# A change to a kernel

A Trainium2 kernel in raw Bass. Each change is traced through the code before it is run; then its result is given, and at the end why.

## The inputs

The reference program's inputs, by name, type and shape:

~~~text
L0_attn_x: float32 [2, 1024, 512]
L0_attn_wq: float32 [512, 512]
L0_attn_bq: float32 [512]
L0_attn_wk: float32 [512, 512]
L0_attn_bk: float32 [512]
L0_attn_wv: float32 [512, 512]
L0_attn_bv: float32 [512]
L0_attn_wo: float32 [512, 512]
L0_attn_bo: float32 [512]
L0_ffn_W_router: float32 [512, 8]
L0_ffn_W_gate: float32 [512, 1376]
L0_ffn_W_up: float32 [512, 1376]
L0_ffn_W_down: float32 [1376, 512]
L0_ffn_sA_gate: float32 [512, 8]
L0_ffn_sB_gate: float32 [8, 1376]
L0_ffn_sA_up: float32 [512, 8]
L0_ffn_sB_up: float32 [8, 1376]
L0_ffn_sA_down: float32 [1376, 8]
L0_ffn_sB_down: float32 [8, 512]
L0_ffn_A_gate: float32 [8, 512, 8]
L0_ffn_B_gate: float32 [8, 8, 1376]
L0_ffn_A_up: float32 [8, 512, 8]
L0_ffn_B_up: float32 [8, 8, 1376]
L0_ffn_A_down: float32 [8, 1376, 8]
L0_ffn_B_down: float32 [8, 8, 512]
L0_ffn_expert_bias: float32 [8]
~~~

## The kernel

This version passes the check below. Parts that the changes do not touch are left out, as marked.

~~~python
import math
from contextlib import ExitStack
import concourse.bass as bass
from concourse import mybir
ALU = mybir.AluOpType
ACT = mybir.ActivationFunctionType
F32 = mybir.dt.float32
F32R = mybir.dt.float32r
P = 128
BATCH, SEQ, D = 2, 1024, 512
TOK = BATCH * SEQ
KD = D // P
TILES = TOK // P
TB = SEQ // P
GT = 4
GN = GT * P
GROUPS = TOK // GN
GB = GROUPS // BATCH
HEADS, DK = 16, 32
# ... lines 20 to 24 left out
DFF = 1376
FC = -(-DFF // P)
# ... lines 27 to 30 left out
UPW = 2 * KD * P
UPB = 2 * 2 * P
UPC = UPW + UPB
DNC = D + ER
DNB = DNC // ER
SHG = P // DK
SHN = -(-FC // SHG)
SH = ER
SL = ER + 2 * R
SH2 = 96
# ... lines 41 to 47 stand in the diff
    "bk": (1, D), "bv": (P, KD, DK), "bo": (1, D), "bq": (P, KD), "a_all": (P, KD, NZ), "ebias": (1, E),
    "ffn_up": (P, FC, UPC), "ffn_dn": (P, FC, DNC), "b_dn": (P, 2, D), "sa_dn": (P, SHN, P), "sb_dn": (P, D),
    "ident": (P, P), "headmask": (P, HC), "headcol": (P, KD, DK), "lomask": (P, 1), "headrow": (P, P), "earlier": (1, E, E), "zmask": (P, 1),
}
def program(nc, dram, out, scr_x, scr_z, scr_att):
    ctx = ExitStack()
    with ctx:
        def sem(name):
            return ctx.enter_context(nc.semaphore(name))
        def sb(name, shape, dt=F32):
            return ctx.enter_context(nc.sbuf_tensor(name, shape, dt))
# ... lines 59 to 66 left out
        bq_c = sb("bq_c", [P, KD])
        nbq = sb("nbq", [P, KD])
        lomask = sb("lomask_sb", [P, 1])
        place = [-(-nc.sbuf_base // 32) * 32]
        def at(name, shape, dt=F32):
            size = 4 * math.prod(shape[1:])
            t = nc.alloc_sbuf_tensor_at(name, shape, dt, offset=place[0])
            place[0] += -(-size // 32) * 32
            assert place[0] <= nc.sbuf_usable_end, (name, place[0])
            return t
# ... lines 77 to 105 stand in the diff
        kcur = at("kcur", [P, BATCH, KD, DK])
        place[0] = m_l_at
        w_raw = at("w_raw", [P, 2, KD, D])
        raw_end = place[0]
        place[0] = end_at
        hmask = at("hmask", [P, HC])
        hrow_raw = at("hrow_raw", [P, P])
# ... lines 113 to 115 left out
        place[0] = base
# ... lines 117 to 128 left out
        place[0] = raw_end
        kexp = at("kexp", [P, D])
        assert place[0] <= qf_at
        place[0] = qf_at
        kf = at("kf", [P, 2, D])
# ... lines 134 to 141 stand in the diff
        krelu = at("krelu", [P, D])
        stats = at("stats", [P, 6])
        mv = at("mv", [P, 2])
# ... lines 145 to 155 left out
        biased = at("biased", [P, E])
        gt = at("gt", [P, E, E])
        eq = at("eq", [P, E, E])
# ... lines 159 to 167 stand in the diff
        x4 = at("x4", [P, 2, GT, 2, KD, P], F32R)
        assert place[0] <= wq_at
        up_h = at("up_h", [P, 2, UPC], F32R)
# ... lines 171 to 176 left out
        place[0] = max(place[0], qf_at)
# ... lines 178 to 184 left out
        zw = at("zw", [P, GN])
        zd1 = at("zd1", [P, GN], F32R)
        zd2 = at("zd2", [P, GN], F32R)
        bank = [ctx.enter_context(nc.psum_tensor(f"bank{i}", [P, 512], F32)) for i in range(2)]
# ... lines 189 to 195 stand in the diff
        ps_q, ps_den, ps_exp, ps_att = [bank[0], bank[1]], bank[2], bank[2:6], [bank[6], bank[7]]
        ps_sh = bank[2:6]
        ps_out, ps_zd, ps_g, ps_u, ps_t = bank[0:4], bank[4], bank[5], bank[6], bank[7]
# ... lines 199 to 204 left out
        dene_done = sem("dene_done")
# ... lines 206 to 215 left out
        kb_done = sem("kb_done")
        kexp_done = sem("kexp_done")
        kf_done = sem("kf_done")
        va_ready = sem("va_ready")
        va_done = sem("va_done")
        vf_done = sem("vf_done")
        vz_ready = sem("vz_ready")
        zraw_done = sem("zraw_done")
# ... lines 224 to 229 left out
        zt_done = sem("zt_done")
        scr_xd = [sem("scr_x_even"), sem("scr_x_odd")]
        scr_zd = sem("scr_zd")
# ... lines 233 to 238 left out
        route_done = sem("route_done")
        krelu_done = sem("krelu_done")
        vare_done = sem("vare_done")
# ... lines 242 to 247 stand in the diff
        kvt_h_done = sem("kvt_h_done")
        kvt_l_done = sem("kvt_l_done")
        m_ready = sem("m_ready")
        m_h_done = sem("m_h_done")
        m_l_done = sem("m_l_done")
        woh_done = sem("woh_done")
        wol_done = sem("wol_done")
        wqh_done = sem("wqh_done")
        wql_done = sem("wql_done")
        hrow_done = sem("hrow_done")
        bdnh_done = sem("bdnh_done")
        zd_ready = sem("zd_ready")
# ... lines 260 to 265 stand in the diff
        qmax_done = sem("qmax_done")
        qexp_done = sem("qexp_done")
        q_done = sem("q_done")
        kcur_done = sem("kcur_done")
        den_ready = sem("den_ready")
        rden_done = sem("rden_done")
        rrh_done = sem("rrh_done")
        rr_done = sem("rr_done")
        exp_ready = sem("exp_ready")
        qn_done = sem("qn_done")
        qnh_done = sem("qnh_done")
        qnl_done = sem("qnl_done")
        att_ready = sem("att_ready")
# ... lines 279 to 286 left out
        upl_done = sem("upl_done")
# ... lines 288 to 308 left out
        def wait(eng, s, value):
            if not isinstance(value, int) or value > 0:
                eng.wait_ge(s, value)
# ... lines 312 to 321 stand in the diff
        def ahead(t, n):
            return not isinstance(t, int) or t + n < TILES
        block = ctx.enter_context(nc.Block())
        @block.sync
        def _(sp):
            def load_x(t, s):
                sp.dma_start(xin[:, s, :], dram["x"][bass.ds(t * P, P), :]).then_inc(xin_in[s], 16)
            load_x(0, 0)
            sp.dma_start(ident[:], dram["ident"]).then_inc(ident_in, 16)
            sp.dma_start(w_raw[:, 0], dram["wkT"]).then_inc(wk_in, 16)
            load_x(1, 1)
            sp.dma_start(w_raw[:, 1], dram["wvT"]).then_inc(wv_in, 16)
# ... lines 334 to 339 stand in the diff
            def store_z(t):
                sp.wait_ge(zt_done, t + 1)
                sp.dma_start(scr_z[:, bass.ds(t, 1)], zt[:].rearrange("p (o k) n -> p o (k n)", o=1).bitcast(F32)
                             ).then_inc(scr_zd, 16)
            def stage1(t, s, more=True):
# ... lines 345 to 348 left out
                sp.dma_start(scr_x[:, bass.ds(t, 1)], xt[:, s:s + 1].rearrange("p o i k n -> p o (i k n)").bitcast(F32)
                             ).then_inc(scr_xd[s], 16)
            stage1(0, 0)
            for dst, name in ((hmask, "headmask"), (hcol, "headcol"), (hrow_raw, "headrow"), (lomask, "lomask"), (bdn_raw, "b_dn"), (sb_dn, "sb_dn")):
                sp.dma_start(dst[:], dram[name]).then_inc(s2_in, 16)
            sp.dma_start(bv_b[:], dram["bv"]).then_inc(s2_in, 16)
            sp.dma_start(bo_b[:], dram["bo"].to_broadcast([P, D])).then_inc(s2_in, 16)
# ... lines 356 to 388 stand in the diff
                             scr_x[:, bass.ds(g * GT, GT)]).then_inc(x4_in, 16)
            def z4_load(g):
                sp.dma_start(z4[:].rearrange("p t k n -> p t (k n)").bitcast(F32), scr_z[:, bass.ds(g * GT, GT)]
                             ).then_inc(z4_in, 16)
            def x3r_load(t, s):
                sp.dma_start(x3r[:, s, :], dram["x"][bass.ds(t * P, P), :]).then_inc(x3r_in[s], 16)
            def att_store(g, more):
                for j in range(GT):
                    t = g * GT + j
                    sp.wait_ge(att_done, t + 1)
                    sp.dma_start(scr_att[bass.ds(t * P, P), :], x3r[:, j, :]).then_inc(att_out, 16)
                if more:
                    sp.wait_ge(att_out, 16 * GT * (g + 1))
# ... lines 402 to 423 stand in the diff
                sp.dma_start(res[:], scr_att[bass.ds(g * GN, GN), :].rearrange("(j p) n -> p j n", p=P)).then_inc(res_in, 16)
            def store(g):
                for j in range(GT):
                    sp.wait_ge(o_done, g * GT + j + 1)
                    sp.dma_start(out[bass.ds((g * GT + j) * P, P), :], res[:, j, :]).then_inc(out_done, 16)
            res_load(0)
            with sp.Fori(0, GROUPS - 1) as g:
                sp.wait_ge(u_ready, g * FC + 1)
# ... lines 432 to 441 left out
        def _(pool):
# ... lines 443 to 454 left out
            tt = nc.gpsimd.tensor_tensor
            def links(t):
                done = 0
# ... lines 458 to 496 left out
            def key_sums(b):
                pool.wait_ge(kvacc_done, (b + 1) * TB // 2 + 1)
                tt(kcur[:, b], hcol[:], kvacc[:, b, :, DK:AUG].to_broadcast([P, KD, DK]), ALU.mult).then_inc(kcur_done, 1)
            pool.wait_ge(s2_in, 16 * STAGE2_LOADS)
            key_sums(0)
# ... lines 502 to 518 stand in the diff
        def _(act):
            def round_to(dst, src):
                return nc.scalar.activation(dst, src, ACT.Copy)
            def tokens_hi(t, s, uses):
                act.wait_ge(xt_ready, t + 1)
                wait(act, scr_xd[s], 16 * uses)
                round_to(xt_h[:, s].rearrange("p k n -> p (k n)"), ps_xt[:]).then_inc(xth_done, 1)
            def lora_out(t):
                act.wait_ge(zt_ready, t + 1)
                act.wait_ge(scr_zd, 16 * (t + 1))
                pst = ps_zt[:, 0:2 * P].rearrange("p (a n) -> p a n", a=2)
                round_to(zt4[:, :, 1], pst)
                round_to(zt4[0:ER, :, 0], pst[0:ER]).then_inc(zhi_done, 1)
            def stage1(t, half, s):
                first = isinstance(t, int) and t == 0
                if ahead(t, 1):
                    tokens_hi(t + 1, 1 - s, half + s)
                act.wait_ge(kb_done, t + 1)
                nc.scalar.activation(krelu[:], kb[:], ACT.Relu, scale=-1.0).then_inc(krelu_done, 1)
                act.wait_ge(krelu_done, t + 1)
                wait(act, kf_done, t)
# ... lines 540 to 549 stand in the diff
                if behind(t, 2):
                    lora_out(t - 2)
            act.sem_inc(scr_zd, 16)
            act.wait_ge(wk_in, 16)
            for k in range(KD):
                round_to(wk_h[:, k], w_raw[:, 0, k]).then_inc(wseth_done, 1)
# ... lines 556 to 558 left out
            for k in range(KD):
                round_to(wv_h[:, k], w_raw[:, 1, k]).then_inc(wseth_done, 1)
            act.wait_ge(a_in, 16)
            round_to(a_h, a_raw[:]).then_inc(wseth_done, 1)
            tiles(act, stage1)
            def kvt_hi(b):
                act.wait_ge(kvt_ready, b + 1)
                wait(act, m_ready, b * KD)
                round_to(kvt_h[:].rearrange("p k n -> p (k n)"), ps_kvt[:]).then_inc(kvt_h_done, 1)
            def m_hi(b, cs):
# ... lines 569 to 580 stand in the diff
                    act.wait_ge(q_ready, n + 1)
# ... lines 582 to 620 stand in the diff
            def split_dn(c, s, through):
                act.wait_ge(d_done, through + 1)
                round_to(dn_h[:, s], dn_raw[:, bass.ds(c, 1), :].rearrange("p o (b n) -> p (o b) n", n=ER)).then_inc(dnh_done, 1)
            def chunk(n, c, s, first=False, last=False, before=None):
# ... lines 625 to 641 left out
            def lora_down_hi(g):
                act.wait_ge(zw_done, g + 1)
                round_to(zd1[:], zw[:])
                round_to(zd2[0:ER, :], zw[0:ER, :]).then_inc(zdh_done, 1)
            def weights_out(g):
                act.wait_ge(wexp_ready, g + 1)
                round_to(wexp[:], ps_t[:]).then_inc(wexp_done, 1)
            def group(g, before=None):
                n = g * FC
# ... lines 651 to 656 stand in the diff
                chunk(n + FC - 1, FC - 1, 0, last=True)
            act.wait_ge(dnm_done, FC)
            act.sem_inc(hidh_done, 1)
            act.wait_ge(qnl_done, GROUPS * KD)
# ... lines 661 to 667 left out
        def _(dve):
            def sub(dst, a, b):
                return nc.vector.tensor_tensor(dst, a, b.bitcast(F32), ALU.subtract)
# ... lines 671 to 691 left out
            def compare(t):
                dve.wait_ge(rden1_done, t + 1)
                nc.vector.reciprocal(score[:], rden1[:]).then_inc(score_done, 1)
                dve.wait_ge(score_done, 2 * t + 1)
                nc.vector.tensor_tensor(biased[:], score[:], eb_b[:], ALU.add).then_inc(score_done, 1)
                dve.wait_ge(score_done, 2 * t + 2)
                other = biased[:].unsqueeze(1).to_broadcast([P, E, E])
                own = biased[:].unsqueeze(2).to_broadcast([P, E, E])
                nc.vector.tensor_tensor(gt[:], other, own, ALU.is_gt)
                nc.vector.tensor_tensor(eq[:], other, own, ALU.is_equal).then_inc(ahead_done, 1)
            def select(t):
                dve.wait_ge(rank_done, t + 1)
                nc.vector.scalar_tensor_tensor(sel[:], rank[:], float(TOP_K), score[:], ALU.is_lt, ALU.mult
                                               ).then_inc(sel_done, 1)
            def lora_weighted(t, s):
                dve.wait_ge(route_done, t + 1)
                wait(dve, zt_ready, t)
                shared = zraw[:, s, 2 * ER:2 * ER + 2 * R].rearrange("p (a o r) -> p a o r", a=2, o=1)
                nc.vector.tensor_scalar(zst[:, :, SH:].rearrange("p a (b c) -> p a b c", c=2 * R)[:, :, 0:3, 0:R],
                                        shared.to_broadcast([P, 2, 3, R]), RSCALE, None, ALU.mult)
                weight = wtok[:, bass.ds(t, 1), :].unsqueeze(3).to_broadcast([P, 1, E, R])
                for a in range(2):
                    last = nc.vector.tensor_tensor(
                        zst[:, a:a + 1, 0:ER].rearrange("p a (e r) -> p a e r", e=E),
                        zraw[:, s, a * ER:(a + 1) * ER].rearrange("p (a e r) -> p a e r", a=1, e=E), weight, ALU.mult)
                last.then_inc(zst_done, 1)
            def lora_lo(t):
                dve.wait_ge(zhi_done, t + 1)
                pst = ps_zt[:, 0:2 * P].rearrange("p (a n) -> p a n", a=2)
                sub(zt4[ER:, :, 0], pst[0:ER], zt4[0:ER, :, 0])
                nc.vector.scalar_tensor_tensor(zt4[ER:, :, 1], zt4[ER:, :, 1].bitcast(F32), zmask[ER:], pst[ER:], ALU.mult, ALU.add
                                               ).then_inc(zt_done, 1)
            def stage1(t, half, s):
                first = isinstance(t, int) and t == 0
                dve.wait_ge(k_ready, t + 1)
                wait(dve, kf_done, t)
                nc.vector.tensor_tensor(kb[:], ps_k[:], bk_b[:], ALU.add).then_inc(kb_done, 1)
# ... lines 729 to 731 left out
                    tokens_lo(t + 1, 1 - s)
                if behind(t, 2):
# ... lines 734 to 743 stand in the diff
                nc.vector.scalar_tensor_tensor(kf[:, s, :], kb[:], 0.0, kexp[:], ALU.max, ALU.add).then_inc(kf_done, 1)
                if isinstance(t, int) and t == TILES - 2:
# ... lines 746 to 748 left out
                dve.wait_ge(vz_ready, t + 1)
                if behind(t, 2):
                    dve.wait_ge(zst_done, t - 1)
# ... lines 752 to 757 stand in the diff
            normalise(0, 0)
            for k in range(KD):
                dve.wait_ge(wseth_done, k + 1)
                sub(wk_l[:, k], w_raw[:, 0, k], wk_h[:, k]).then_inc(wsetl_done, 1)
# ... lines 762 to 764 left out
            for k in range(KD):
                dve.wait_ge(wseth_done, KD + k + 1)
                sub(wv_l[:, k], w_raw[:, 1, k], wv_h[:, k]).then_inc(wsetl_done, 1)
# ... lines 768 to 783 left out
            def kvt_lo(b):
                dve.wait_ge(kvt_h_done, b + 1)
                sub(kvt_l[:].rearrange("p k n -> p (k n)"), ps_kvt[:], kvt_h[:].rearrange("p k n -> p (k n)")
                    ).then_inc(kvt_l_done, 1)
            def m_lo(b, cs):
                for c in cs:
                    dve.wait_ge(m_h_done, b * KD + c + 1)
                    sub(m_l[:, b, c], ps_m[b][c][:], m_h[:, b, c]).then_inc(m_l_done, 1)
# ... lines 792 to 804 stand in the diff
                    dve.wait_ge(att_ready, t + 1)
                    dve.wait_ge(xbo_done, t + 1)
                    nc.vector.tensor_tensor(x3r[:, j, :], x3r[:, j, :], banks[j % 2][:], ALU.add
                                            ).then_inc(att_done, 1)
            def up_rows(c):
                return up_raw[:, bass.ds(c, 1), :].rearrange("p o n -> p (o n)")
            def split_up_w(c, s, nth):
                dve.wait_ge(uph_done, nth)
                return sub(up_l[:, s, :], up_rows(c)[:, 0:UPW], up_h[:, s, 0:UPW])
# ... lines 814 to 818 left out
            def split_up(c, s, nth):
                split_up_w(c, s, nth)
                split_up_b(c, s).then_inc(upl_done, 1)
            def shared_down(g, n=SHG):
                for i in range(n):
                    c = (g - 1) * SHG + i
# ... lines 825 to 888 stand in the diff
                    ).then_inc(dnl_done, 1)
            def chunk(n, c, s, last=False, due=None):
                start = isinstance(n, int) and n == 0
# ... lines 892 to 948 left out
        def _(pe):
# ... lines 950 to 967 left out
            def keys_by_values(t, pair, s):
# ... lines 969 to 979 left out
            def lora_transposed(t):
                pe.wait_ge(zst_done, t + 1)
                wait(pe, zt_done, t)
                for k in range(2):
                    last = nc.tensor.transpose(ps_zt[:, k * P:(k + 1) * P], zst[:, k, :], ident[:])
                last.then_inc(zt_ready, 1)
            def stage1(t, half, s):
                first = isinstance(t, int) and t == 0
# ... lines 988 to 1007 left out
            def keep_busy(dst, n):
                for _ in range(n):
                    nc.tensor.matmul(dst[:, 0:P], ident[:], ident[:], start=True, stop=True)
# ... lines 1011 to 1015 left out
            def kv_transposed(b):
                pe.wait_ge(kvm_done, b + 1)
                wait(pe, kvt_l_done, b)
# ... lines 1019 to 1055 stand in the diff
                wait(pe, qn_done, g * KD)
                for c in range(KD):
                    strip = slice(c * DK, (c + 1) * DK)
                    nc.tensor.matmul(ps_exp[c][:], hrow[strip, :], rr[strip, :], start=True, stop=True).then_inc(exp_ready, 1)
            def attention(g, js, banks=ps_att):
                pe.wait_ge(qnl_done, (g + 1) * KD)
                for j in js:
                    t = g * GT + j
                    if j >= 2:
                        pe.wait_ge(att_done, t - 1)
                    for c in range(KD):
                        rhs = [m[:, bass.ds(g // GB, 1), c, :].rearrange("p o n -> p (o n)") for m in (m_h, m_l)]
# ... lines 1068 to 1092 stand in the diff
                pe.wait_ge(sa_in, 16)
                pe.wait_ge(dn_in, 16 * (cs[-1] + 1))
                pe.wait_ge(qn_done, g * KD)
                for c in cs:
                    strip = slice(c % SHG * DK, (c % SHG + 1) * DK)
                    nc.tensor.matmul(ps_sh[c % SHG][:], sa_dn[strip, c // SHG, :], sb_dn[strip, :],
                                     start=True, stop=True).then_inc(sh_ready, 1)
            def group3(g, more=True):
                queries(g, (1, 2, 3))
                shared_down(g)
                attention(g - 1, (0, 1))
                denominators(g)
                attention(g - 1, (2, 3))
# ... lines 1106 to 1113 stand in the diff
                if isinstance(n, int) and n == 0:
                    free, n = ((qn_done, GROUPS * KD - 1), (att_done, TILES - GT - 2))[a]
                if first:
# ... lines 1117 to 1166 left out
            def group(g, before=None):
# ... lines 1168 to 1195 left out
def kernel(**inputs):
# ... lines 1197 to 1218 left out
    ffn_up = np.zeros((P, FC, UPC), f32)
# ... lines 1220 to 1234 left out
    zmask = np.zeros((P, 1), f32)
# ... lines 1236 to 1238 left out
    lomask = np.zeros((P, 1), f32)
# ... lines 1240 to 1260 left out
    dram, feeds = {}, {}
    for name, shape in INPUTS.items():
        feeds[f"in_{name}"] = np.ascontiguousarray(arrays[name])
        assert feeds[f"in_{name}"].shape == shape
        dram[name] = nc.dram_tensor(f"in_{name}", shape, F32, kind="ExternalInput").ap()
    out = nc.dram_tensor("out_0", (TOK, D), F32, kind="ExternalOutput").ap()
    scr_x = nc.dram_tensor("scr_x", (P, TILES, 2 * KD * P), F32, kind="Internal").ap()
# ... lines 1268 to 1272 left out
~~~

## The check

Each version is built for the chip and then run in the instruction-level simulator with its race detector on. The run must end, and the outputs must be finite and agree with the reference within bounds. A version can fail by a data race, a semaphore race, a deadlock, NaN or inf, wrong values, a read of memory that it has not written, or a refusal by the build. The simulator fills memory that was never written with NaN and refuses most reads of bytes that still belong to an earlier tile. The race detector takes semaphore waits and drains, with what follows from them, as order. Queue order serves between TensorE's matmuls and transposes, except in the row-tile case below; on another engine it does not order a compute instruction's write after an earlier compute instruction's read, whatever the distance. It also counts as data races, when nothing orders them, two engines on one PSUM bank and 32-partition quadrant, reads included; two matmuls from different row tiles of one tiling mode into one bank and quadrant; and two Pool instructions in which different Q7 cores both read or both write the same 16 partitions, the cores being counted from each operand's start partition. A wait on an engine's compute instruction covers its earlier compute instructions. Most reads of SBUF or PSUM bytes last written under another tensor's name are refused, padding included.

## Change 1, to the kernel above

~~~diff
--- before.py
+++ after.py
@@ -41,7 +41,10 @@
 EPS_LN, EPS = 1e-5, 1e-8
 RSCALE = 1.0 / R
 STAGE2_LOADS = 10
-WO_PART = {TILES - KD + k: k for k in range(KD)}
+SPLIT_FROM = TILES - 2 * KD
+WQ_PART = {SPLIT_FROM + k: k for k in range(KD)}
+WO_PART = {SPLIT_FROM + KD + k: k for k in range(KD)}
+WO_CHUNK, X3_CHUNK, WQ_CHUNK = 2, 5, 8
 ROUTE_STEPS = 10
 INPUTS = {
     "x": (TOK, D), "wkT": (P, KD, D), "wvT": (P, KD, D), "wqT": (P, KD, D), "woT": (P, KD, D),
@@ -77,29 +80,39 @@
         up_at = place[0]
         up_raw = at("up_raw", [P, FC, UPC])
         base = place[0]
-        LATE = -(-2 * KD * D // UPC)
-        place[0] = up_at + 4 * (FC - LATE) * UPC
+        place[0] = up_at + 4 * WO_CHUNK * UPC
         wo_h = at("wo_h", [P, KD, D], F32R)
         wo_l = at("wo_l", [P, KD, D], F32R)
+        assert place[0] <= up_at + 4 * X3_CHUNK * UPC
+        place[0] = up_at + 4 * X3_CHUNK * UPC
+        x3a = at("x3a", [P, GT, 2, KD, P], F32R)
+        assert place[0] <= up_at + 4 * WQ_CHUNK * UPC
+        place[0] = up_at + 4 * WQ_CHUNK * UPC
+        wq_h = at("wq_h", [P, KD, D], F32R)
+        wq_l = at("wq_l", [P, KD, D], F32R)
         assert place[0] <= base
         place[0] = base
         x3 = at("x3", [P, GT, 2, KD, P], F32R)
         m_h = at("m_h", [P, BATCH, KD, D], F32R)
         wq_at = place[0]
-        wq_h = at("wq_h", [P, KD, D], F32R)
-        wq_l = at("wq_l", [P, KD, D], F32R)
+        kvt_h = at("kvt_h", [P, KD, P], F32R)
+        kvt_l = at("kvt_l", [P, KD, P], F32R)
+        place[0] = wq_at + 4 * UPC
+        den = at("den", [P, GN])
+        qf_even = at("qf_even", [P, KD, GN])
+        assert place[0] == wq_at + 4 * 2 * KD * D
         qexp = at("qexp", [P, 2, GN])
-        den = qexp[:, 0, :]
         m_l_at = place[0]
         m_l = at("m_l", [P, BATCH, KD, D], F32R)
         hrow = at("hrow", [P, P], F32R)
         sa_dn = at("sa_dn_sb", [P, SHN, P])
         qf_at = place[0]
-        qf = at("qf", [P, KD, GN])
+        qf = [qf_even, at("qf_odd", [P, KD, GN])]
         qn_h = at("qn_h", [P, KD, GN], F32R)
         qn_l = at("qn_l", [P, KD, GN], F32R)
         end_at = place[0]
         rr = at("rr", [P, GN], F32R)
+        x3r_at = place[0]
         x3r = at("x3r", [P, GT, D])
         hcol_at = place[0]
         hcol = at("hcol", [P, KD, DK])
@@ -134,8 +147,6 @@
         vf = at("vf", [P, 2, KD, HC, AUG])
         stage2_at = place[0]
         kvm = at("kvm", [P, BATCH, KD, P])
-        kvt_h = at("kvt_h", [P, KD, P], F32R)
-        kvt_l = at("kvt_l", [P, KD, P], F32R)
         place[0] = stage2_at
         xin = at("xin", [P, 2, D])
         kb = at("kb", [P, D])
@@ -159,9 +170,13 @@
         rank = at("rank", [P, E])
         sel = at("sel", [P, E])
         ssum = at("ssum", [P, 4])
+        zt4_at = place[0]
+        place[0] = x3r_at + 4 * 2 * D
         zst = at("zst", [P, 2, P])
+        zt = at("zt", [P, 2 * 2, P], F32R)
         zmask = at("zmask_sb", [P, 1])
-        zt = at("zt", [P, 2 * 2, P], F32R)
+        assert place[0] <= hcol_at
+        place[0] = zt4_at
         zt4 = zt[:].rearrange("p (a b) n -> p a b n", b=2)
         assert place[0] <= end_at, (place[0], end_at)
         place[0] = base
@@ -189,7 +204,7 @@
         pair = ctx.enter_context(nc.psum_tensor("bank23", [P, 2, 512], F32))
         bank += [pair[:, 0, :], pair[:, 1, :]]
         bank += [ctx.enter_context(nc.psum_tensor(f"bank{i}", [P, 512], F32)) for i in range(4, 8)]
-        ps_kvt, ps_m = bank[7], [[bank[4], bank[5]] * 2, [bank[3], bank[7], bank[6], bank[1]]]
+        ps_kvt, ps_m = bank[7], [[bank[4], bank[5], bank[3], bank[6]], bank[2:6]]
         ps_xt, ps_k, ps_kv, ps_zt = bank[0], bank[1], bank[2], bank[6]
         ps_va, ps_vz = bank[4][:, 0:VA], bank[5][:, 0:P + NZ]
         ps_z = bank[5][:, P:P + NZ]
@@ -242,6 +257,7 @@
         s2_in = sem("s2_in")
         nbq_done = sem("nbq_done")
         up_in = sem("up_in")
+        up_late_in = sem("up_late_in")
         dn_in = sem("dn_in")
         kvm_done = sem("kvm_done")
         kvt_ready = sem("kvt_ready")
@@ -260,6 +276,7 @@
         sa_in = sem("sa_in")
         sh_ready = sem("sh_ready")
         dnm_done = sem("dnm_done")
+        x3a_in = sem("x3a_in")
         x3_in = sem("x3_in")
         q_ready = sem("q_ready")
         qrelu_done = sem("qrelu_done")
@@ -312,10 +329,10 @@
         def tiles(eng, body):
             body(0, 0, 0)
             body(1, 0, 1)
-            with eng.Fori(0, TILES // 2 - 3) as p:
+            with eng.Fori(0, SPLIT_FROM // 2 - 1) as p:
                 body(2 * p + 2, p + 1, 0)
                 body(2 * p + 3, p + 1, 1)
-            for t in range(TILES - 4, TILES):
+            for t in range(SPLIT_FROM, TILES):
                 body(t, t // 2, t % 2)
         def behind(t, n):
             return not isinstance(t, int) or t >= n
@@ -334,6 +351,11 @@
             sp.dma_start(a_raw[:], dram["a_all"]).then_inc(a_in, 16)
             sp.wait_ge(ln_done, 1)
             load_x(2, 0)
+            def x3a_load(j):
+                for s in range(2):
+                    sp.wait_ge(scr_xd[s], 16 * (j + 1))
+                sp.dma_start(x3a[:, bass.ds(j, 1)].rearrange("p t i k n -> p t (i k n)").bitcast(F32), scr_x[:, bass.ds(j, 1)]
+                             ).then_inc(x3a_in, 16)
             def x3_load(g):
                 sp.dma_start(x3[:].rearrange("p t i k n -> p t (i k n)").bitcast(F32), scr_x[:, bass.ds(g * GT, GT)]
                              ).then_inc(x3_in, 16)
@@ -356,33 +378,35 @@
             sp.wait_ge(wsetl_done, 2 * KD)
             sp.dma_start(w_raw[:, 0], dram["woT"]).then_inc(s2_in, 16)
             sp.dma_start(w_raw[:, 1], dram["wqT"]).then_inc(s2_in, 16)
-            def load_up(c):
-                sp.dma_start(up_raw[:, bass.ds(c, 1)], dram["ffn_up"][:, bass.ds(c, 1)]).then_inc(up_in, 16)
+            def load_up(c, done=up_in):
+                sp.dma_start(up_raw[:, bass.ds(c, 1)], dram["ffn_up"][:, bass.ds(c, 1)]).then_inc(done, 16)
             def load_dn(c):
                 sp.dma_start(dn_raw[:, bass.ds(c, 1)], dram["ffn_dn"][:, bass.ds(c, 1)]).then_inc(dn_in, 16)
             stage1(1, 1)
-            with sp.Fori(0, TILES // 2 - 3) as p:
+            with sp.Fori(0, GT) as p:
                 stage1(2 * p + 2, 0)
                 store_z(2 * p)
-                load_up(p)
+                x3a_load(p)
                 load_dn(2 * p)
                 stage1(2 * p + 3, 1)
                 store_z(2 * p + 1)
                 load_dn(2 * p + 1)
-            load_up(TILES // 2 - 3)
-            for c in range(TILES - 6, FC):
-                load_dn(c)
-            for t in range(TILES - 4, TILES):
+            for t in range(2 * GT + 2, TILES):
                 stage1(t, t % 2, more=(t + 3 < TILES))
                 if t < TILES - 1:
                     store_z(t - 2)
+                if t < FC:
+                    load_dn(t - 2)
+                elif t == FC:
+                    load_dn(FC - 2)
+                    load_dn(FC - 1)
+                elif t < FC + 3:
+                    load_up(t - FC - 1)
             sp.wait_ge(k_ready, TILES)
-            for s in range(2):
-                sp.wait_ge(scr_xd[s], 16 * TILES // 2)
-            x3_load(0)
+            x3_load(1)
             sp.wait_ge(kf_done, TILES)
             sp.dma_start(sa_dn[:], dram["sa_dn"]).then_inc(sa_in, 16)
-            for t in range(TILES - 3, TILES):
+            for t in range(TILES - 3, TILES - 1):
                 store_z(t)
             def x4_load(g):
                 sp.dma_start(x4[:, bass.ds(g % 2, 1)].rearrange("p o t i k n -> p (o t) (i k n)").bitcast(F32),
@@ -402,22 +426,29 @@
                     for j in range(GT):
                         x3r_load((g + 1) * GT + j, j)
             sp.wait_ge(q_ready, KD)
-            x3_load(1)
+            for c in range(X3_CHUNK, WQ_CHUNK):
+                load_up(c)
             sp.wait_ge(bdn_done, 1)
-            for j in range(GT):
+            for j in range(2):
                 x3r_load(j, j)
+            store_z(TILES - 1)
+            sp.wait_ge(scr_zd, 16 * (TILES + 1))
+            for j in range(2, GT):
+                x3r_load(j, j)
+            sp.wait_ge(q_ready, KD * 2)
+            x3_load(2)
             sp.wait_ge(m_ready, BATCH * KD)
-            early = TILES // 2 - 2
-            for c in range(early, FC - GROUPS + 2):
+            for c in range(WO_CHUNK, X3_CHUNK):
                 load_up(c)
-            with sp.Fori(0, GROUPS - 2) as g:
-                sp.wait_ge(q_ready, KD * (g + 2))
-                x3_load(g + 2)
-                load_up(g + FC - GROUPS + 2)
-                att_store(g, True)
+            att_store(0, True)
+            sp.wait_ge(q_ready, KD * 3)
+            x3_load(3)
+            att_store(1, True)
             sp.wait_ge(q_ready, KD * GROUPS)
             x4_load(0)
             z4_load(0)
+            for c in range(WQ_CHUNK, FC):
+                load_up(c, up_late_in)
             att_store(GROUPS - 2, True)
             att_store(GROUPS - 1, False)
             def res_load(g):
@@ -502,17 +533,18 @@
             route(TILES - 2, more=False)
             route(TILES - 1, more=False)
             key_sums(1)
-            def residual(g):
-                for j in range(GT):
+            def residual(g, js=range(GT)):
+                for j in js:
                     pool.wait_ge(x3r_in[j], 16 * (g + 1))
                     nc.gpsimd.tensor_tensor(x3r[:, j, :], x3r[:, j, :], bo_b[:], ALU.add).then_inc(xbo_done, 1)
             def normalised_lo(g):
                 for c in range(KD):
                     pool.wait_ge(qnh_done, g * KD + c + 1)
-                    tt(qn_l[:, c, :], qf[:, c, :], qn_h[:, c, :].bitcast(F32), ALU.subtract).then_inc(qnl_done, 1)
+                    tt(qn_l[:, c, :], qf[g % 2][:, c, :], qn_h[:, c, :].bitcast(F32), ALU.subtract).then_inc(qnl_done, 1)
+            residual(0, (0, 1))
             normalised_lo(0)
-            residual(0)
-            with pool.Fori(1, GROUPS) as g:
+            residual(0, (2, 3))
+            for g in range(1, GROUPS):
                 normalised_lo(g)
                 residual(g)
         @block.scalar
@@ -540,10 +572,11 @@
                 nc.scalar.activation(kexp[:], krelu[:], ACT.Exp, scale=-1.0).then_inc(kexp_done, 1)
                 act.wait_ge(va_ready, t + 1)
                 round_to(vf[:, s, 0:KD - 1, :, 0:DK], ps_va.rearrange("p (k h n) -> p k h n", h=HC, n=DK)).then_inc(va_done, 1)
+                if isinstance(t, int) and t in WQ_PART:
+                    act.wait_ge(s2_in, 16 * STAGE2_LOADS)
+                    round_to(wq_h[:, WQ_PART[t]], w_raw[:, 1, WQ_PART[t]]).then_inc(wqh_done, 1)
                 if isinstance(t, int) and t in WO_PART:
-                    k = WO_PART[t]
-                    act.wait_ge(s2_in, 16 * STAGE2_LOADS)
-                    round_to(wo_h[:, k], w_raw[:, 0, k]).then_inc(woh_done, 1)
+                    round_to(wo_h[:, WO_PART[t]], w_raw[:, 0, WO_PART[t]]).then_inc(woh_done, 1)
                 act.wait_ge(zraw_done, t + 1)
                 round_to(vf[:, s, KD - 1, :, 0:DK], ps_vz[:, 0:P].rearrange("p (h n) -> p h n", n=DK)).then_inc(vf_done, 1)
                 nc.scalar.activation(rexp[:], zraw[:, s, NZ - E:], ACT.Exp, scale=-1.0).then_inc(rexp_done, 1)
@@ -569,12 +602,6 @@
                 for c in cs:
                     act.wait_ge(m_ready, b * KD + c + 1)
                     round_to(m_h[:, b, c], ps_m[b][c][:]).then_inc(m_h_done, 1)
-            kvt_hi(0)
-            act.wait_ge(vz_ready, TILES)
-            for s in range(2):
-                act.wait_ge(scr_xd[s], 16 * TILES // 2)
-            for k in range(KD):
-                round_to(wq_h[:, k], w_raw[:, 1, k]).then_inc(wqh_done, 1)
             def queries(g, cs=range(KD)):
                 for c in cs:
                     n = g * KD + c
@@ -582,39 +609,54 @@
                     wait(act, q_done, n - 1)
                     nc.scalar.activation(qexp[:, c % 2, :], ps_q[c % 2][:], ACT.Relu, scale=-1.0,
                                          bias=nbq[:, c:c + 1]).then_inc(qrelu_done, 1)
+                    nc.scalar.activation(qf[g % 2][:, c, :], ps_q[c % 2][:], ACT.Relu, bias=bq_c[:, c:c + 1]
+                                         ).then_inc(qmax_done, 1)
                     act.wait_ge(qrelu_done, n + 1)
                     nc.scalar.activation(qexp[:, c % 2, :], qexp[:, c % 2, :], ACT.Exp, scale=-1.0).then_inc(qexp_done, 1)
+            def reciprocal_hi(g):
+                act.wait_ge(rden_done, g + 1)
+                round_to(rr[:], den[:]).then_inc(rrh_done, 1)
+            def normalised_hi(g, cs):
+                wait(act, att_ready, g * GT)
+                for c in cs:
+                    act.wait_ge(qn_done, g * KD + c + 1)
+                    round_to(qn_h[:, c, :], qf[g % 2][:, c, :]).then_inc(qnh_done, 1)
             def normalised(g, more=True):
-                act.wait_ge(rden_done, g + 1)
-                round_to(rr[:], den).then_inc(rrh_done, 1)
-                wait(act, att_ready, g * GT)
-                for c in range(KD):
-                    if c == 2 and more:
-                        queries(g + 1, (0,))
-                    act.wait_ge(qn_done, g * KD + c + 1)
-                    round_to(qn_h[:, c, :], qf[:, c, :]).then_inc(qnh_done, 1)
+                reciprocal_hi(g)
+                normalised_hi(g, (0, 1))
+                if more:
+                    queries(g + 1, (0,))
+                normalised_hi(g, (2, 3))
             def split_up(c, s, through):
                 act.wait_ge(u_ready, through + 1)
                 round_to(up_h[:, s, :], up_raw[:, bass.ds(c, 1), :].rearrange("p o n -> p (o n)")).then_inc(uph_done, 1)
-            m_hi(0, (0, 1))
-            round_to(hrow[:], hrow_raw[:]).then_inc(hrow_done, 1)
+            kvt_hi(0)
+            act.wait_ge(kb_done, TILES)
+            for s in range(2):
+                act.wait_ge(scr_xd[s], 16 * TILES // 2)
             act.wait_ge(nbq_done, 1)
             queries(0, (0,))
-            m_hi(0, (2, 3))
+            act.wait_ge(kf_done, TILES)
+            round_to(hrow[:], hrow_raw[:]).then_inc(hrow_done, 1)
+            queries(0, (1,))
             lora_out(TILES - 2)
             round_to(bdn[:], bdn_raw[:]).then_inc(bdnh_done, 1)
+            queries(0, (2, 3))
+            m_hi(0, range(KD))
             kvt_hi(1)
-            queries(0, (1,))
-            queries(0, (2, 3))
+            queries(1, (0,))
+            reciprocal_hi(0)
+            queries(1, (1,))
+            normalised_hi(0, range(KD))
             lora_out(TILES - 1)
+            queries(1, (2, 3))
             m_hi(1, range(KD))
-            normalised(0)
-            with act.Fori(1, GROUPS - 1) as g:
-                queries(g, (1, 2, 3))
-                normalised(g)
+            normalised(1)
+            queries(2, (1, 2, 3))
+            normalised(2)
             queries(GROUPS - 1, (1, 2, 3))
             act.wait_ge(q_done, GROUPS * KD)
-            act.wait_ge(up_in, 16 * FC)
+            act.wait_ge(up_in, 16 * WQ_CHUNK)
             split_up(0, 0, 0)
             normalised(GROUPS - 1, more=False)
             split_up(1, 1, 0)
@@ -651,6 +693,8 @@
                 chunk(n, 0, 0, first=True, before=before)
                 chunk(n + 1, 1, 1)
                 weights_out(g)
+                if before is None:
+                    act.wait_ge(up_late_in, 16 * (FC - WQ_CHUNK))
                 with act.Fori(0, (FC - 3) // 2) as i:
                     chunk(n + 2 * i + 2, 2 * i + 2, 0)
                     chunk(n + 2 * i + 3, 2 * i + 3, 1)
@@ -734,10 +778,6 @@
                     lora_weighted(t - 2, s)
                 if ahead(t, 2):
                     stats_of(t + 2, s, half + 1)
-                if isinstance(t, int) and t in WO_PART and t > TILES - KD:
-                    k = WO_PART[t] - 1
-                    dve.wait_ge(woh_done, k + 1)
-                    sub(wo_l[:, k], w_raw[:, 0, k], wo_h[:, k]).then_inc(wol_done, 1)
                 if not first:
                     select(t - 1)
                 dve.wait_ge(kexp_done, t + 1)
@@ -752,6 +792,14 @@
                 nc.vector.tensor_copy(zraw[:, s], ps_z).then_inc(zraw_done, 1)
                 if s == 0 and not first:
                     key_values(t - 1, half - 1)
+                if isinstance(t, int) and t in WQ_PART:
+                    k = WQ_PART[t]
+                    dve.wait_ge(wqh_done, k + 1)
+                    sub(wq_l[:, k], w_raw[:, 1, k], wq_h[:, k]).then_inc(wql_done, 1)
+                if isinstance(t, int) and t in WO_PART:
+                    k = WO_PART[t]
+                    dve.wait_ge(woh_done, k + 1)
+                    sub(wo_l[:, k], w_raw[:, 0, k], wo_h[:, k]).then_inc(wol_done, 1)
                 if behind(t, 2):
                     lora_lo(t - 2)
             stats_of(0, 0, 0)
@@ -792,13 +840,9 @@
             def queries(g, cs=range(KD)):
                 for c in cs:
                     n = g * KD + c
-                    dve.wait_ge(qrelu_done, n + 1)
-                    wait(dve, qnl_done, n - KD + 1)
-                    nc.vector.tensor_scalar(qf[:, c, :], ps_q[c % 2][:], bq_c[:, c:c + 1], 0.0, ALU.add, ALU.max
-                                            ).then_inc(qmax_done, 1)
                     dve.wait_ge(qmax_done, n + 1)
                     dve.wait_ge(qexp_done, n + 1)
-                    nc.vector.tensor_tensor(qf[:, c, :], qf[:, c, :], qexp[:, c % 2, :], ALU.add).then_inc(q_done, 1)
+                    nc.vector.tensor_tensor(qf[g % 2][:, c, :], qf[g % 2][:, c, :], qexp[:, c % 2, :], ALU.add).then_inc(q_done, 1)
             def attention(g, js, banks=ps_att):
                 for j in js:
                     t = g * GT + j
@@ -825,64 +869,69 @@
                     dve.wait_ge(sh_ready, c + 1)
                     w = dn_raw[:, bass.ds(c, 1), 0:D].rearrange("p o n -> p (o n)")
                     nc.vector.scalar_tensor_tensor(w, ps_sh[i][:], RSCALE, w, ALU.mult, ALU.add).then_inc(dnm_done, 1)
-            def group(g, first=False, last=False):
-                if not first:
+            def reciprocals(g):
+                dve.wait_ge(den_ready, g + 1)
+                nc.vector.tensor_scalar(den[:], ps_den[:], EPS, None, ALU.add).then_inc(dene_done, 1)
+                dve.wait_ge(dene_done, g + 1)
+                nc.vector.reciprocal(den[:], den[:]).then_inc(rden_done, 1)
+            def reciprocal_lo(g):
+                dve.wait_ge(rden_done, g + 1)
+                dve.wait_ge(rrh_done, g + 1)
+                nc.vector.scalar_tensor_tensor(rr[:], rr[:].bitcast(F32), lomask[:], den[:], ALU.mult, ALU.add
+                                               ).then_inc(rr_done, 1)
+            def scaled(g, cs):
+                for c in cs:
+                    dve.wait_ge(exp_ready, g * KD + c + 1)
+                    nc.vector.tensor_tensor(qf[g % 2][:, c, :], qf[g % 2][:, c, :], ps_exp[c][:], ALU.mult).then_inc(qn_done, 1)
+            def group(g, last=False):
+                if g > 1:
                     queries(g, (1, 2, 3))
                     shared_down(g, FC - (GROUPS - 2) * SHG if last else SHG)
-                    attention(g - 1, (0,))
-                    if last:
-                        split_up_w(0, 0, 1).then_inc(upl_done, 1)
-                    attention(g - 1, (1,))
-                dve.wait_ge(den_ready, g + 1)
-                nc.vector.tensor_scalar(den, ps_den[:], EPS, None, ALU.add).then_inc(dene_done, 1)
-                dve.wait_ge(dene_done, g + 1)
-                nc.vector.reciprocal(den, den).then_inc(rden_done, 1)
-                dve.wait_ge(rden_done, g + 1)
-                dve.wait_ge(rrh_done, g + 1)
-                nc.vector.scalar_tensor_tensor(rr[:], rr[:].bitcast(F32), lomask[:], den, ALU.mult, ALU.add
-                                               ).then_inc(rr_done, 1)
-                if first:
-                    dve.wait_ge(scr_zd, 16 * (TILES + 1))
-                else:
-                    attention(g - 1, (2, 3))
+                attention(g - 1, (0,))
+                if g == 1:
+                    shared_down(g)
+                if last:
+                    split_up_w(0, 0, 1).then_inc(upl_done, 1)
+                attention(g - 1, (1,))
+                reciprocals(g)
+                reciprocal_lo(g)
+                attention(g - 1, (2, 3))
                 if last:
                     split_up_b(0, 0).then_inc(upb_done, 1)
-                def scaled(c):
-                    dve.wait_ge(exp_ready, g * KD + c + 1)
-                    nc.vector.tensor_tensor(qf[:, c, :], qf[:, c, :], ps_exp[c][:], ALU.mult).then_inc(qn_done, 1)
-                for c in range(KD):
-                    if c == 2 and first:
-                        m_lo(1, (2, 3))
-                    if c == 3 and not last:
-                        queries(g + 1, (0,))
-                    scaled(c)
+                scaled(g, (0, 1, 2))
+                if not last:
+                    queries(g + 1, (0,))
+                scaled(g, (3,))
+            compare(TILES - 1)
             kvt_lo(0)
+            lora_weighted(TILES - 2, TILES % 2)
+            select(TILES - 1)
+            queries(0, (0,))
             key_values(TILES - 1, TILES // 2 - 1)
-            dve.wait_ge(woh_done, KD)
-            sub(wo_l[:, KD - 1], w_raw[:, 0, KD - 1], wo_h[:, KD - 1]).then_inc(wol_done, 1)
-            for k in range(KD):
-                dve.wait_ge(wqh_done, k + 1)
-                sub(wq_l[:, k], w_raw[:, 1, k], wq_h[:, k]).then_inc(wql_done, 1)
-            m_lo(0, (0, 1))
             heads_of(1)
-            lora_weighted(TILES - 2, TILES % 2)
-            queries(0, (0,))
-            m_lo(0, (2, 3))
-            lora_lo(TILES - 2)
-            compare(TILES - 1)
-            select(TILES - 1)
-            kvt_lo(1)
             queries(0, (1,))
             lora_weighted(TILES - 1, (TILES - 1) % 2)
+            lora_lo(TILES - 2)
+            queries(0, (2,))
             dve.wait_ge(bdnh_done, 1)
             sub(bdn[0:ER, 1], bdn_raw[0:ER, 1], bdn[0:ER, 1]).then_inc(bdn_done, 1)
-            queries(0, (2, 3))
+            queries(0, (3,))
+            m_lo(0, (0, 1))
+            reciprocals(0)
+            m_lo(0, (2,))
             dve.wait_ge(bdn_done, 1)
+            reciprocal_lo(0)
+            m_lo(0, (3,))
+            scaled(0, (0, 1))
+            queries(1, (0,))
+            scaled(0, (2, 3))
+            queries(1, (1,))
+            kvt_lo(1)
             lora_lo(TILES - 1)
-            m_lo(1, (0, 1))
-            group(0, first=True)
-            with dve.Fori(1, GROUPS - 1) as g:
-                group(g)
+            queries(1, (2, 3))
+            m_lo(1, range(KD))
+            group(1)
+            group(2)
             def split_dn(c, s, nth):
                 dve.wait_ge(dnh_done, nth)
                 sub(dn_l[:, s], dn_raw[:, bass.ds(c, 1), :].rearrange("p o (b n) -> p (o b) n", n=ER), dn_h[:, s]
@@ -1019,37 +1068,36 @@
                 for c in range(KD):
                     last = nc.tensor.transpose(ps_kvt[:, c * P:(c + 1) * P], kvm[:, b, c, :], ident[:])
                 last.then_inc(kvt_ready, 1)
-            def m_of(b, cs):
+            def m_of(b):
                 pe.wait_ge(kvt_l_done, b + 1)
                 pe.wait_ge(wol_done, KD)
-                for c in cs:
-                    if b == 0:
-                        wait(pe, m_l_done, c - 1)
+                for c in range(KD):
                     product(ps_m[b][c][:], (kvt_h[:, c, :], kvt_l[:, c, :]), (wo_h[:, c, :], wo_l[:, c, :]),
                             True, True).then_inc(m_ready, 1)
-            kv_transposed(0)
-            keys_by_values(TILES - 1, TILES // 2 - 1, 1)
-            def queries(g, cs=range(KD), first=False):
+            def queries(g, cs=range(KD)):
                 if 0 in cs:
-                    pe.wait_ge(x3_in, 16 * (g + 1))
+                    if g == 0:
+                        pe.wait_ge(x3a_in, 16 * GT)
+                        pe.wait_ge(wql_done, KD)
+                    else:
+                        pe.wait_ge(x3_in, 16 * g)
+                x = x3 if g else x3a
                 for c in cs:
                     wait(pe, qmax_done, g * KD + c - 1)
                     for k in range(KD):
-                        if first:
-                            pe.wait_ge(wql_done, k + 1)
                         cols = slice(c * P, (c + 1) * P)
-                        rhs = (x3[:, :, 0, k, :], x3[:, :, 1, k, :])
+                        rhs = (x[:, :, 0, k, :], x[:, :, 1, k, :])
                         last = product(ps_q[c % 2][:], (wq_h[:, k, cols], wq_l[:, k, cols]), rhs,
                                        k == 0, k == KD - 1)
                     last.then_inc(q_ready, 1)
             def denominators(g):
                 pe.wait_ge(kcur_done, g // GB + 1)
-                wait(pe, qn_done, (g - 1) * KD + 1 if isinstance(g, int) else g * KD - KD + 1)
+                wait(pe, qn_done, (g - 1) * KD + 1)
                 pe.wait_ge(q_done, (g + 1) * KD)
                 wait(pe, dnm_done, min(g * SHG, FC))
                 wait(pe, rden_done, g)
                 for c in range(KD):
-                    last = nc.tensor.matmul(ps_den[c * DK:(c + 1) * DK, :], kcur[:, g // GB, c, :], qf[:, c, :], start=True, stop=True)
+                    last = nc.tensor.matmul(ps_den[c * DK:(c + 1) * DK, :], kcur[:, g // GB, c, :], qf[g % 2][:, c, :], start=True, stop=True)
                 last.then_inc(den_ready, 1)
             def expand(g):
                 pe.wait_ge(rr_done, g + 1)
@@ -1068,25 +1116,6 @@
                         cols = slice(j * P, (j + 1) * P)
                         last = product(banks[j % 2][:], (qn_h[:, c, cols], qn_l[:, c, cols]), rhs, c == 0, c == KD - 1)
                     last.then_inc(att_ready, 1)
-            pe.wait_ge(vf_done, TILES)
-            pe.wait_ge(zraw_done, TILES)
-            m_of(0, (0, 1))
-            pe.wait_ge(kb_done, TILES)
-            queries(0, (0,), first=True)
-            lora_transposed(TILES - 2)
-            m_of(0, (2, 3))
-            kv_transposed(1)
-            queries(0, (1, 2, 3))
-            lora_transposed(TILES - 1)
-            m_of(1, (0, 1))
-            denominators(0)
-            pe.wait_ge(zt_done, TILES)
-            m_of(1, (2, 3))
-            keep_busy(bank[0], 20)
-            pe.wait_ge(hrow_done, 1)
-            expand(0)
-            queries(1, (0,))
-            pe.wait_ge(m_l_done, BATCH * KD)
             def shared_down(g):
                 cs = range((g - 1) * SHG, min(g * SHG, FC))
                 pe.wait_ge(s2_in, 16 * STAGE2_LOADS)
@@ -1106,8 +1135,38 @@
                 expand(g)
                 if more:
                     queries(g + 1, (0,))
-            for g in range(1, GROUPS - 1):
-                group3(g)
+            kv_transposed(0)
+            queries(0, (0,))
+            keys_by_values(TILES - 1, TILES // 2 - 1, 1)
+            pe.wait_ge(kb_done, TILES)
+            queries(0, (1,))
+            lora_transposed(TILES - 2)
+            queries(0, (2,))
+            kv_transposed(1)
+            queries(0, (3,))
+            pe.wait_ge(vf_done, TILES)
+            pe.wait_ge(zraw_done, TILES)
+            pe.wait_ge(zt_done, TILES - 1)
+            m_of(0)
+            denominators(0)
+            queries(1, (0, 1))
+            pe.wait_ge(m_l_done, KD)
+            lora_transposed(TILES - 1)
+            pe.wait_ge(hrow_done, 1)
+            expand(0)
+            queries(1, (2, 3))
+            pe.wait_ge(qn_done, KD)
+            m_of(1)
+            pe.wait_ge(zt_done, TILES)
+            attention(0, (0,))
+            pe.wait_ge(m_l_done, BATCH * KD)
+            shared_down(1)
+            attention(0, (1,))
+            denominators(1)
+            attention(0, (2, 3))
+            expand(1)
+            queries(2, (0,))
+            group3(2)
             def gate_or_up(g, n, s, a, first=False):
                 pe.wait_ge(upl_done, n + 1)
                 dst, free, ready = ((ps_g, silu_done, g_ready), (ps_u, h_done, u_ready))[a]
~~~

### Trace

1. The hunks, in order.
- Constants: the WQ split goes to t=8..11, the WO split to t=12..15. Chunk offsets are 2, 5 and 8.
- SBUF: wo, x3a and wq move inside `up_raw`. kvt, den and `qf_even` sit at `wq_at`. zst/zt/zmask move into x3r slots 2 and 3.
- PSUM: `ps_m` becomes banks 4,5,3,6 and banks 2..5.
- Semaphores: `up_late_in` and `x3a_in` are new.
- SP: x3a loads, new order of load_up/load_dn/x3/x3r, scr_xd wait before the first x3 load dropped.
- Pool: residual(0) split in two, loop unrolled.
- ACT: max(q+b,0) moves here, and the prologue is reordered.
- DVE and PE: prologues reordered, group 0 and 1 written out, `qf[g % 2]`.

2. Space. UPC=1536, so a chunk is 6144 B. wo: 12288+16384=28672 ≤ 30720. x3a: 30720+16384=47104 ≤ 49152. wq: 49152+16384=65536 ≤ 67584. At `wq_at`: kvt takes 4096, den 6144..8192, qf_even 8192..16384, and the equality assert gives 16384. zst+zt+zmask = 1024+2048+32 from x3r+4096, below 8192. All asserts hold.

3. Load counts. dn: p=0..3 gives 0..7, t=10 gives 8, t=11 gives 9 and 10, so 11. up_in: 0,1, then 5,6,7, then 2,3,4, which is 8 and matches `16 * WQ_CHUNK`. up_late_in: 8,9,10 is 3, matching. z stores: 0..7, 8..12, 13,14, then 15. Each is issued once.

4. Can partial increments meet x3a_load's wait? At p=1 the even semaphore has tiles 0,2,4 issued and the wait is 32. ACT's `wait(act, scr_xd[s], 16 * uses)` precedes tile 4's xt_h, so tile 2 was complete before tile 4 could be stored. Odd has exactly 1 and 3 issued. x3a tile 1 is covered. At p=3 both reach 64, so DRAM tiles 0..7 are complete for `x3_load(1)`.

5. Does x3_load(2) see tiles 8..11? SP waits q_ready 8. PE queries(0, c=2) waited qmax_done 1, which ACT issues after scr_xd reached 128 on both. Covered, and tiles 12..15 likewise.

6. Did the removed scr_xd wait before the first x3 load protect xt? The stage-1 layout at `base` is left out. The retained `sp.wait_ge(k_ready, TILES)` covers key-weight reads; an xt overlap cannot be shown. Similarly `kvt_hi(0)` writes bytes at wq_at before ACT's scr_xd wait, where the old wq_h write came after one. Whether xt occupies those bytes is not printed. This stays an open risk.

7. Overwrites in up_raw. Chunks 5..7 over x3a: SP waits q_ready 4, the end of PE's x3a reads. Chunks 2..4 over wo: m_ready 8. Chunks 8..10 over wq: q_ready 16. Each wait is on the last PE reader. The wq split reads w_raw[1] after s2_in 160 (6+2+2 loads), and PE waits wql_done 4.

8. x3r slots 2,3 over zst/zt/zmask: SP waits zt_done 16, stores tile 15, then waits `16 * (TILES + 1)` = 272, the seeded 16 plus 16 stores. PE's zst reads precede zt_done 16. Slots 0,1 over the raw bias: bdn_done, after DVE waited bdnh_done. Closed.

9. Group 0 by hand. PE queries c=0, keys_by_values(15), c=1, lora(14), c=2, kv_transposed(1), c=3. ACT matches: kvt_hi(0), q0, hrow, q1, lora_out(14), bdn, q2, q3, m_hi(0). DVE does lora_weighted(14) before q0 and heads_of(1) before q1, so zst_done 15 and kvm_done 2 arrive. ACT n=2 waits q_done 1. No cycle.

10. m_of(0) banks. Banks 4 and 5: vf_done and zraw_done 16. Bank 6: zt_done 15. Bank 3 has no stage-1 use; bank 2, which denominators(0) writes: key_values(15) is before lora_lo(14) on DVE, so zt_done 15 covers it. Then lora_transposed(15) reuses bank 6 after m_l_done 4. expand(0) uses banks 2..5 after rr_done 1 (den read over) and m_l_done 4.

11. Next trips. PE queries(1,0) precedes expand(0); ACT takes it before reciprocal_hi(0); DVE reciprocal_lo(0) follows. ACT q1 of group 1 waits q_done 4. normalised_hi(0) needs qn_done 4, which DVE reaches after queries(1,(0,)). m_of(1) waits qn_done 4 and kvt_l_done 2, so banks 2..5 and kvt are released. DVE kvt_lo(1) waits kvt_h_done 2, behind ACT's m_ready 4. Attention(0) takes bank 6 after zt_done 16 and bank 7 after kvt_l_done 2.

12. qf reuse. ACT writes qf_even for group 2 inside normalised(1), after normalised_hi(1) waited att_ready 4. PE attention(0) waited qnl_done 4, so Pool's reads of qf_even are over; PE's denominators(0) is earlier too. qf_odd for group 3 follows att_ready 8 in the same way. The removed qnl_done wait is replaced by this chain.

13. rr over hrow_raw and bias bytes: ACT reads them before q1 and q2; qexp_done, q_done, den_ready and rden_done lead back to reciprocal_hi(0). DVE's bdn read is before rden_done.

14. Last group. split_up(0) writes wq_at..+6144, over kvt, long read. split_up(1) covers den and part of qf_even: qn_done 16 follows reciprocal_lo(3), and att_ready 12 implies qnl_done 12. up_l's placement is left out; if it follows up_h, slot 0 meets qf_even chunks 2,3, whose readers finish before att_ready 9. m_l over w_raw: m_ready follows wol_done 4. SP x3_load(3) after att_store(0) needs att_done 4, reached without group 3.

15. Weighing. No printed line gives a cycle, a wrong count or an uncovered read. The riskiest visible access is ACT's direct write of qf_even in group 2, closed by `wait(act, att_ready, g * GT)`. The kvt_h write at wq_at and the dropped scr_xd wait rest on hidden layout; if they fail, a data race comes first. The forecast is a pass.

Verdict before the run: it passes the check (chance of passing: 66 in 100).

### Result

The version passed the check.

## Why change 1 passed

A near version failed with a data race:

~~~text
RaceCondition: Single-core race (core 0)
READ(zmask_sb_115) without proper synchronization with prior op WRITE(qn_l_67) which is Pool instruction #265, but this READ is only synchronized with Pool instructions through #260.
Prior Instruction I-659 :  PL TensorTensor wait:S[qnh_done]>=2 out=[dt.float32r@qn_l_67_set+512:[[2048, 128], [1, 512]]] in=[dt.float32@qf_even_60_set+512:[[2048, 128], [1, 512]], dt.float32@qn_h_66_set+512:[[2048, 128], [1, 512]]] op=AluOpType.subtract  update:S[qnl_done]++1
[cut]
~~~

From that version to this one:

~~~diff
--- before.py
+++ after.py
@@ -171,9 +171,9 @@
         sel = at("sel", [P, E])
         ssum = at("ssum", [P, 4])
-        zmask = at("zmask_sb", [P, 1])
         zt4_at = place[0]
         place[0] = x3r_at + 4 * 2 * D
         zst = at("zst", [P, 2, P])
         zt = at("zt", [P, 2 * 2, P], F32R)
+        zmask = at("zmask_sb", [P, 1])
         assert place[0] <= hcol_at
         place[0] = zt4_at
~~~

The place most easily broken is the mask that DVE's `lora_lo` reads. After change 1, `lora_lo(TILES - 1)` comes after `scaled(0, (2, 3))`. Those multiplies release ACT's `qn_h` and Pool's `normalised_lo(0)`, so `qn_l` may already be written when the mask is read.

In the near version `zmask` stood before `zt4_at`, under `qn_l`. The message names that pair: Pool's `qn_l` write at `qnh_done` >= 2 against a read of `zmask_sb`. The reader is likely `lora_lo(TILES - 1)`, since `lora_lo(TILES - 2)` precedes every `scaled`. No DVE wait before that read covers `qnl_done`, and a clobbered mask would be wrong data; its value was not run.

Here `zmask` follows `zt` at `x3r_at` + 4096 + 1024 + 2048 = +7168, inside x3r slot 3. Its next writer is SP's load of that slot, behind `sp.wait_ge(scr_zd, 16 * (TILES + 1))`. The last z store waits for `zt_done` 16, which the mask-reading instruction itself raises.

The starting kernel kept the mask near `zst` safely, because `lora_lo(TILES - 1)` preceded `group(0, first=True)` and all its `scaled` calls. The rule is from the message: an access needs a wait chain to an earlier write of the same bytes by another engine.

On a chip. No chip run of this version is shown, and a pass in the simulator leaves that open.

The trace in hindsight. Step 8 decided it: it puts zst, zt and zmask in x3r slots 2 and 3 and closes their reuse with `zt_done` 16 and `scr_zd` 272, which recounts as 16 × 17. It did not ask what the old place would have met, so `qn_l` against the mask is never mentioned, and step 15 names `qf_even` as the riskiest access instead.

Step 6 left the `kvt_h` bytes and the dropped `scr_xd` wait open; the pass settles both for the simulator. Steps 8 ("over the raw bias"), 13 ("bias bytes") and 14 (`up_l`) rest on left-out placements.

To carry over. When a reordering moves the last reader of an early-stage buffer behind the signal that starts writes to later tensors, check every operand of that reader, one-column constants included, for overlap with those tensors and for a wait chain to their writers.
